# Graph max-aggregation layer followed by a mixture-of-experts feed-forward layer

A Trainium2 kernel in raw Bass, and a series of changes to it. Each change is traced through the code, then its result is given.

The kernel is a sequence of blocks in which each engine runs its own instruction stream and semaphores order the streams. The first block normalises 25 tiles of node rows, projects them, applies Relu and stores the rows in `h_dram`. The second walks 26 groups of 16 edge columns: Pool gathers rows through the indices in the two halves of `idxg`, Scalar scales them by edge weight into `run`, Vector folds a segmented running maximum and the sync engine stores it. The semaphores `s_idx`, `s_gat`, `s_scaled`, `s_fold` and `s_rst` chain these steps, while the first eight turns of the same loop, and a step right after them, also split the expert weights into high and low fp16 parts. Later blocks gather the maxima at segment ends, add their projections to the base rows, gate each row to two experts and accumulate the expert outputs into `out`.

## The inputs

The reference program's inputs, by name, type and shape:

~~~text
x: float32 [3125, 256]
src: int32 [53125]
dst: int32 [53125]
edge_weight1: float32 [53125, 1]
L0_gnn_W_pool: float32 [256, 256]
L0_gnn_b_pool: float32 [256]
L0_gnn_W_self: float32 [256, 256]
L0_gnn_b_self: float32 [256]
L0_gnn_W_neigh: float32 [256, 256]
L0_gnn_b_neigh: float32 [256]
L0_ffn_Wg: float32 [256, 8]
L0_ffn_bg: float32 [8]
L0_ffn_W1: float32 [8, 256, 1024]
L0_ffn_b1: float32 [8, 1024]
L0_ffn_W2: float32 [8, 1024, 256]
L0_ffn_b2: float32 [8, 256]
~~~

## The kernel

This version passes the check below. Parts that the changes do not touch are left out, as marked.

~~~python
import concourse.bass as bass
from concourse import mybir
from contextlib import ExitStack
F32 = mybir.dt.float32
BF16 = mybir.dt.bfloat16
F16 = mybir.dt.float16
I32 = mybir.dt.int32
U32 = mybir.dt.uint32
ALU = mybir.AluOpType
ACT = mybir.ActivationFunctionType
AX = mybir.AxisListType
P = 128
N, D = 3125, 256
KD = D // P
NT = -(-N // P)
TAIL = N - (NT - 1) * P
E = 53125
COLS = 416
ETAIL = E - (P - 1) * COLS
G = 16
GROUPS = COLS // G
NEXP, HID = 8, 1024
KH = HID // P
CAP = NT * P
MOE_TILES = (2 * N + NEXP * (P - 1)) // P
QCOLS = NEXP * NT
XW = D + NEXP
SIGN = 2000
XSCALE = 1024.0
TOP = 13
EPS = 1e-5
NEG = -3.0e38
NOWHERE = 1.0e6
PAD_DST = 8191
NG = 4
PIECES = 8
RING = 4
TURNS = MOE_TILES // RING
CREDIT = 2
def gnn_moe(nc, x, src, dst, ew, Wp, bp, Ws, bs, Wn, bn, Wg, bg, W1, b1, W2, b2, out):
    ctx = ExitStack()
    with ctx:
        def sb(name, shape, dt=F32):
            return ctx.enter_context(nc.sbuf_tensor(name, shape, dt))
        def sem(name):
            return ctx.enter_context(nc.semaphore(name))
        def sems(name, n):
            return [sem(f"{name}{i}") for i in range(n)]
        h_dram = nc.dram_tensor("h_rows", (NT * P, D), F32).ap()
        run_dram = nc.dram_tensor("running_max", (P * COLS, D), F32).ap()
        x2_dram = nc.dram_tensor("ffn_in", (NT * P, XW), F32).ap()
        w2_split = nc.dram_tensor("w2_parts", (NEXP, P, 2 * KH * D), F16).ap()
# ... lines 53 to 55 left out
        ARENA = W2_AT + NEXP * KH * D
        arena = sb("arena", [P, ARENA])
        at = [B1_AT]
        def carve(shape, dt=F32):
            n = 1
            for s in shape:
                n *= s
            words = n if dt not in (BF16, F16) else n // 2
            v = arena[:, at[0]:at[0] + words]
            at[0] += words
            if dt != F32:
                v = v.bitcast(dt)
            if len(shape) == 2:
                v = v.rearrange("p (a b) -> p a b", b=shape[1])
            elif len(shape) == 3:
                v = v.rearrange("p (a b c) -> p a b c", b=shape[1], c=shape[2])
            return v
        gath = carve([G, D])
        run = carve([2, G, D])
        iota_b = carve([P], BF16)
        oh_lo = carve([G, P], BF16)
        oh_hi = carve([G, 32], BF16)
        src_i = carve([COLS + G], I32)
        dst_i = carve([COLS], I32)
        lo_f = carve([COLS])
        hi_f = carve([COLS])
        w_e = carve([COLS])
        flag = carve([COLS])
        wsT = carve([KD, D])
        bsn_b = carve([2, D])
        idxg = carve([2, G], I32)
        firstlast = carve([2, P])
        fl_b = carve([2, P])
        newseg = carve([P])
        scanflag = carve([P])
        stT = carve([KD, P])
        carT = carve([KD, P])
        fix_i = carve([1], I32)
        fix_f = carve([4])
        WCH = KD * HID
        wst = carve([2, WCH])
        w2st = carve([2, WCH], F16)
        end_edges = at[0]
        at[0] = B1_AT
# ... lines 100 to 108 left out
        at[0] = B1_AT + G * D
        part_i = carve([COLS], I32)
        dst_f = carve([COLS])
        first_row = carve([COLS])
        MIDDLE, LATE = 2, 1
        at[0] = ARENA - (MIDDLE + LATE) * KH * D
# ... lines 115 to 128 left out
        nowhere = carve([NT])
        slot_i = carve([2, NT], I32)
        half_i = carve([2, 2, NT], I32)
        w12 = carve([2, NT])
        assert at[0] <= ARENA - LATE * KH * D
# ... lines 134 to 167 left out
        pcol = sb("pcol", [P, 1])
        eps = sb("eps", [P, 1])
        st = sb("st", [P, NT + 1, 6])
        mean = sb("mean", [P, NT + 1])
        var = sb("var", [P, NT + 1])
        rstd = sb("rstd", [P, NT + 1])
        tmp = sb("tmp", [P, NT + 1])
        deg = sb("deg", [P, NT])
        dmask = sb("dmask", [P, NT])
        dcum = sb("dcum", [P, NT])
        end_f = sb("end_f", [P, NT])
        end_i = sb("end_i", [P, NT], I32)
        ei = sb("ei", [P, 2 * NG], I32)
        wm8 = sb("wm8", [P, PIECES])
        wm = sb("wm", [P, 2])
        wm1 = sb("wm1", [1, 2])
        sc1 = sb("sc1", [1, 2, 2])
# ... lines 185 to 192 left out
        bnd = sb("bnd", [P, 4, NEXP])
        q_tok = sb("q_tok", [P, QCOLS + MOE_TILES], I32)
        zrow = sb("zrow", [P, 32])
        tl = sb("tl", [1, 4, NEXP])
        tl_i = sb("tl_i", [1, NEXP], I32)
        tab_f = sb("tab_f", [1, 3, MOE_TILES])
        tab_e = sb("tab_e", [1, MOE_TILES + RING])
        pack_f = sb("pack_f", [1, TURNS])
        packs = sb("packs", [1, TURNS], I32)
        c_tab = sb("c_tab", [1, MOE_TILES], I32)
        ps = ctx.enter_context(nc.psum_tensor("ps", [P, 8, 512], F32))
        s_memx, s_eps, s_prep = sem("x_tail_zeroed"), sem("eps_set"), sem("edge_pads_set")
# ... lines 205 to 224 left out
        def settle(eng):
            eng.sem_inc(s_past, 1)
# ... lines 227 to 230 left out
        CHUNK = NT // 5
        FIRSTS = 2 * CHUNK
# ... lines 233 to 244 left out
            dve.scalar_tensor_tensor(out=v, in0=v, scalar=1.0 / D, in1=t, op0=ALU.mult, op1=ALU.add)\
               .then_inc(ready, 1)
        def flat(t):
            return t.rearrange("p t e -> p (t e)")
        def col(t, n):
            return t[:, bass.ds(n, 1)]
        def tile_of(t, n):
            return t[:, bass.ds(n, 1), :].rearrange("p a d -> p (a d)")
        def x_tile(n):
            return xs[:, bass.ds(n, 1), 0:D].rearrange("p a d -> p (a d)")
        with nc.Block() as block:
            @block.sync
            def _(sp):
                def load(dst_ap, src_ap, s):
                    sp.dma_start(dst_ap, src_ap).then_inc(s, 16)
                for c in range(4):
                    load(xs[:, c * CHUNK:(c + 1) * CHUNK, 0:D], x_v[:, c * CHUNK:(c + 1) * CHUNK, :], s_x[c])
                sp.wait_ge(s_memx, 1)
                load(xs[:, 4 * CHUNK:NT - 1, 0:D], x_v[:, 4 * CHUNK:NT - 1, :], s_x[4])
                load(xs[0:TAIL, NT - 1, 0:D], x[(NT - 1) * P:N, :], s_x[4])
                sp.wait_ge(s_prep, 3)
                for t, a in ((src_i[:, 0:COLS], src.rearrange("(p c) -> p c", c=1)),
                             (dst_i, dst.rearrange("(p c) -> p c", c=1)), (w_e, ew)):
                    load(t[0:P - 1, :], a[0:(P - 1) * COLS, :].rearrange("(p c) o -> p (c o)", c=COLS), s_edge)
                    load(t[P - 1:P, 0:ETAIL], a[(P - 1) * COLS:E, :].rearrange("(p c) o -> p (c o)", c=ETAIL), s_edge)
                def store(n, q):
                    sp.wait_ge(s_hr, n + 1 + CREDIT)
                    sp.dma_start(tile_of(h_v, n), hr[:, q, :]).then_inc(s_hst[q], 16)
                with sp.Fori(0, NT // 2) as it:
                    for q in range(2):
                        store(it * 2 + q, q)
                store(NT - 1, 0)
                sp.wait_ge(s_hst[0], 16 * (NT // 2 + 1))
                sp.wait_ge(s_hst[1], 16 * (NT // 2))
                sp.wait_ge(s_edge, 16 * 6)
            @block.gpsimd
            def _(pool):
                pool.memset(src_i[:, :], 0).then_inc(s_prep, 1)
                pool.memset(dst_i[:, :], PAD_DST).then_inc(s_prep, 1)
                pool.memset(w_e[:, :], 0.0).then_inc(s_prep, 1)
                pool.memset(ident[:, :], 0.0).then_inc(s_memc, 1)
                pool.memset(ones[:, :], 1.0).then_inc(s_memc, 1)
                pool.memset(tri_lt[:, :], 1.0).then_inc(s_memc, 1)
                pool.memset(tri_le[:, :], 1.0).then_inc(s_memc, 1)
                pool.memset(valid[:, :], 1.0).then_inc(s_memc, 1)
                pool.wait_ge(s_memc, 5)
                pool.affine_select(out=ident[:, :], in_=ident[:, :], compare_op=ALU.not_equal, fill=1.0,
                                   base=0, pattern=[[-1, P]], channel_multiplier=1).then_inc(s_const, 1)
                pool.affine_select(out=tri_lt[:, :], in_=tri_lt[:, :], compare_op=ALU.is_gt, fill=0.0,
                                   base=0, pattern=[[1, P]], channel_multiplier=-1).then_inc(s_const, 1)
                pool.affine_select(out=tri_le[:, :], in_=tri_le[:, :], compare_op=ALU.is_ge, fill=0.0,
                                   base=0, pattern=[[1, P]], channel_multiplier=-1).then_inc(s_const, 1)
                pool.affine_select(out=valid[:, :], in_=valid[:, :], compare_op=ALU.is_ge, fill=0.0,
                                   base=N - 1, pattern=[[-P, NT]], channel_multiplier=-1).then_inc(s_const, 1)
                pool.iota(iota_r[:, :], [[1, P]], base=0, channel_multiplier=0,
                          allow_small_or_imprecise_dtypes=True).then_inc(s_const, 1)
                pool.iota(tok_f[:, :], [[P, NT]], base=0, channel_multiplier=1,
                          allow_small_or_imprecise_dtypes=True).then_inc(s_const, 1)
                pool.iota(pcol[:, :], [[0, 1]], base=-1, channel_multiplier=COLS,
                          allow_small_or_imprecise_dtypes=True).then_inc(s_const, 1)
            @block.vector
            def _(dve):
                dve.memset(xs[:, NT - 1:NT + 1, :], 0.0).then_inc(s_memx, 1)
                dve.memset(zrow[:, :], 0.0).then_inc(s_eps, 1)
                dve.memset(eps[:, :], EPS).then_inc(s_eps, 1)
                dve.sem_inc(s_xn, CREDIT)
                dve.sem_inc(s_hs, CREDIT)
                link = linker(dve)
                def stats(n):
                    dve.bn_stats(st[:, bass.ds(n, 1), :].rearrange("p a b -> p (a b)"), x_tile(n)).then_inc(s_st, 1)
                def statistics(a, b, turn):
                    dve.wait_ge(s_st, b)
                    moments(dve, link, a, b, s_var)
                    dve.wait_ge(s_std, turn)
                    dve.reciprocal(rstd[:, a:b], rstd[:, a:b]).then_inc(s_rstd, 1)
                    dve.wait_ge(s_rstd, turn)
                for c in range(2):
# ... lines 322 to 325 left out
                def norm(n, q):
                    dve.wait_ge(s_tps, n - 1 + CREDIT)
                    dve.tensor_scalar(xn[:, q, :], x_tile(n), col(mean, n), col(rstd, n),
                                      ALU.subtract, ALU.mult).then_inc(s_xn, 1)
                def bias(n, q):
# ... lines 331 to 352 left out
            def _(act):
                def load(dst_ap, src_ap):
                    act.dma_start(dst_ap, src_ap).then_inc(s_ld, 16)
                act.dma_start(w_nat[:, 0, :, :], Wp.rearrange("(c p) k -> p c k", p=P)).then_inc(s_wp, 16)
                act.dma_start(bp_b[:, :], bp.partition_broadcast(P)).then_inc(s_wp, 16)
                for i, w in ((1, Ws), (2, Wn)):
                    load(w_nat[:, i, :, :], w.rearrange("(c p) k -> p c k", p=P))
                load(bsn_b[:, 0, :], bs.partition_broadcast(P))
                load(bsn_b[:, 1, :], bn.partition_broadcast(P))
                load(wg_s[:, :, :], Wg.rearrange("(c p) k -> p c k", p=P))
                load(bg_b[:, :], bg.partition_broadcast(P))
                load(b1_n[:, :], b1.rearrange("e (c p) -> (e c) p", p=P))
                act.sem_inc(s_xT, CREDIT)
                act.sem_inc(s_hr, CREDIT)
                def evac_weight(i):
                    act.wait_ge(s_wps, i + 1)
                    wT = (wpT, wsT, wnT[:, :, :])[i]
                    act.activation(wT.rearrange("p b o -> p (b o)"), ps[:, i, :], ACT.Copy).then_inc(s_wT, 1)
                def deviations(a, b, turn):
                    act.wait_ge(s_var, turn)
                    act.activation(rstd[:, a:b], var[:, a:b], ACT.Sqrt, bias=eps[:, 0:1]).then_inc(s_std, 1)
                act.wait_ge(s_eps, 2)
                act.activation(wm[:, 0:1], eps[:, 0:1], ACT.Sqrt)
                evac_weight(0)
                deviations(0, FIRSTS, 1)
                def evac(n, q):
                    act.wait_ge(s_tps, n + 1 + CREDIT)
                    act.wait_ge(s_y, n - 1 + CREDIT)
                    act.activation(xT[:, q, :, :].rearrange("p c t -> p (c t)"), ps[:, 6 + q, 0:D],
                                   ACT.Copy).then_inc(s_xT, 1)
                def relu(it, n, q):
                    act.wait_ge(s_hs, n + 1 + CREDIT)
                    act.wait_ge(s_hst[q], 16 * it)
                    act.activation(hr[:, q, :], hs[:, q, :], ACT.Relu).then_inc(s_hr, 1)
                evac(0, 0)
                for it in turns(act, FIRSTS // 2 - 1):
                    for q in range(2):
                        evac(it * 2 + q + 1, 1 - q)
                        relu(it, it * 2 + q, q)
                deviations(FIRSTS, NT + 1, 2)
                evac_weight(1)
                evac_weight(2)
                with act.Fori(FIRSTS // 2 - 1, NT // 2) as it:
                    for q in range(2):
                        evac(it * 2 + q + 1, 1 - q)
                        relu(it, it * 2 + q, q)
                relu(NT // 2, NT - 1, 0)
            @block.tensor
            def _(pe):
# ... lines 402 to 439 left out
                product(NT - 1, 0)
        s_ep, s_idx = sem("edge_arrays_ready"), sem("group_indices_ready")
        s_gat = sems("rows_gathered", G)
        s_scaled = sem("row_scaled")
        s_fold = sem("running_max_ready")
        s_rst = sems("group_stored", 2)
        s_oh, s_cnt = sem("one_hots_ready"), sem("group_counted")
        s_bxn, s_btp, s_bxT, s_by, s_bx = (sem("base_xn"), sem("base_transposed"), sem("base_xT"),
                                           sem("base_product"), sem("base_ready"))
        s_q, s_q2, s_cb = sem("edges_vector_chain"), sem("base_vector_chain"), sem("counts_cleared")
        s_dg, s_flp, s_ct, s_cs, s_cc, s_cr = (
            sem("diagonals_ready"), sem("first_last_on_rows"), sem("carries_transposed"), sem("carries_scanned"), sem("carries_back"), sem("joined_rows_ready"))
        s_bd, s_bm = sem("b1_maxima_ready"), sem("b1_maxima_on_all")
        s_v, s_js, s_fixi = sem("first_ends_gathered"), sem("joined_rows_stored"), sem("first_end_index")
        s_dgr, s_dsum = sem("degrees_ready"), sem("degree_sums_ready")
        qn = [0]
        s_wld, s_wmx, s_wmt, s_wm1, s_wsb, s_wsc, s_whi, s_wlo = (
            sems("weights_loaded", 2), sem("row_maxima"), sem("row_maxima_turned"), sem("chunk_scale"),
            sem("chunk_scale_on_all"), sem("scale_kept"), sems("high_parts_made", 2), sems("low_parts_made", 2))
        s_wsk = sem("inverse_kept")
        PIECE = WCH // PIECES
        INDEX_AT, HIGH_AT, BASE_AT = 1, 8, 11
        WLINKS = 4
        EXPONENT = 0xFF << 23
        s_w2s, s_wq = sem("w2_parts_stored"), sem("scale_vector_chain")
        w1_p = arena[:, W1_AT:B1_AT].bitcast(F16).rearrange("p (e a k) -> p e a k", e=NEXP, a=2)
        run_v = run_dram.rearrange("(p t) d -> p t d", t=COLS)
        IOTA_H = iota_r[:, 0:32].unsqueeze(1).to_broadcast([P, G, 32])
        FIRST, LAST = 0, NEXP - 1
        def groups(eng, body, between=None):
            for it in turns(eng, NEXP):
                body(it, True)
            if between:
                between()
            with eng.Fori(NEXP, GROUPS // 2) as it:
                body(it, False)
        with nc.Block() as block:
            @block.sync
            def _(sp):
                def store_w2(it):
                    sp.wait_ge(s_wlo[1], it)
                    sp.dma_start(w2_split[bass.ds(it - 1, 1)].rearrange("e p k -> p (e k)"),
                                 w2st.rearrange("p a k -> p (a k)")).then_inc(s_w2s, 16)
                def load_weights(it, k):
                    sp.wait_ge(s_wlo[k], it)
                    w = (W1, W2)[k][bass.ds(it, 1)].rearrange("e (c p) h -> p (e c) h", p=P)
                    sp.dma_start(wst[:, k, :].rearrange("p (c h) -> p c h", c=(KD, KH)[k]), w)\
                      .then_inc(s_wld[k], 16)
                def body(it, weights):
                    for k in range(2):
                        g = it * 2 + k
                        for half in range(2):
                            sp.wait_ge(s_fold, g * G + G + (half + 1) * G // 2)
                            settle(sp)
                            if half == 1 and weights and (k == 0 or it is not LAST):
                                load_weights(it + k, 1 - k)
                            sp.dma_start(run_v[:, bass.ds(g * G + half * G // 2, G // 2), :],
                                         run[:, k, half * G // 2:(half + 1) * G // 2, :]).then_inc(s_rst[k], 16)
                        if weights and k == 0 and it is not FIRST:
                            store_w2(it)
                load_weights(0, 0)
                for it in turns(sp, LAST):
                    body(it, True)
                body(LAST, True)
                with sp.Fori(NEXP, GROUPS // 2) as it:
                    body(it, False)
                store_w2(NEXP)
                for k in range(2):
                    sp.wait_ge(s_rst[k], 32 * (GROUPS // 2))
                sp.wait_ge(s_w2s, 16 * NEXP)
            @block.gpsimd
            def _(pool):
                last_h, last_run = pool.to_reg(NT * P - 1), pool.to_reg(P * COLS - 1)
                pool.tensor_copy(idxg[:, 0, :], src_i[:, 0:G]).then_inc(s_idx, 1)
                with pool.Fori(0, GROUPS // 2) as it:
                    for k in range(2):
                        g = it * 2 + k
                        pool.wait_ge(s_idx, g + 1)
                        for s in range(G):
                            pool.wait_ge(s_scaled, g * G + s + 1)
                            settle(pool)
                            pool.indirect_dma_start(gath[:, s, :], None, h_dram,
                                                    bass.IndirectOffsetOnAxis(idxg[:, k, s:s + 1], 0),
                                                    bounds_check=last_h, oob_is_err=False)\
                                .then_inc(s_gat[s], 16)
                for k in range(2):
                    pool.wait_ge(s_rst[k], 32 * (GROUPS // 2))
                pool.wait_ge(s_fixi, 1)
                pool.indirect_dma_start(vrow[:, :], None, run_dram, bass.IndirectOffsetOnAxis(fix_i[:, 0:1], 0),
                                        bounds_check=last_run, oob_is_err=False).then_inc(s_v, 16)
                pool.wait_ge(s_cr, 1)
                pool.indirect_dma_start(run_dram, bass.IndirectOffsetOnAxis(fix_i[:, 0:1], 0), vfix[:, :], None,
                                        bounds_check=last_run, oob_is_err=False).then_inc(s_js, 16)
                pool.wait_ge(s_js, 16)
            @block.scalar
            def _(act):
                act.sem_inc(s_scaled, G)
                act.wait_ge(s_ep, 1)
                def high(e, k):
                    act.wait_ge(s_wsc, e * 2 + k + 1)
                    if k == 1:
                        act.wait_ge(s_w2s, e * 16)
                    part = w2st[:, 0, :] if k else w1_p[:, bass.ds(e, 1), 0, :].rearrange("p e k -> p (e k)")
                    act.activation(part, wst[:, k, :], ACT.Copy, scale=wsc[:, k, 0:1]).then_inc(s_whi[k], 1)
                def body(it, weights):
                    for k in range(2):
                        g = it * 2 + k
                        act.wait_ge(s_rst[k], it * 32)
                        act.wait_ge(s_fold, g * G + 1)
                        for s in range(G):
                            act.wait_ge(s_gat[s], g * 16 + 16)
                            act.activation(run[:, k, s, :], gath[:, s, :], ACT.Copy,
                                           scale=col(w_e, g * G + s)).then_inc(s_scaled, 1)
                            if s == 2:
                                act.wait_ge(s_btp, g + 1)
                                act.activation(xT[:, 0, :, :].rearrange("p c t -> p (c t)"), ps[:, 6, 0:D],
                                               ACT.Copy).then_inc(s_bxT, 1)
                            if weights and s == HIGH_AT and not (it is FIRST and k == 0):
                                high(it - 1 + k, 1 - k)
                groups(act, body, lambda: high(NEXP - 1, 1))
                act.wait_ge(s_ct, 1)
                act.activation(stT.rearrange("p c t -> p (c t)"), ps[:, 0, 0:D], ACT.Copy).then_inc(s_cc, 1)
            @block.vector
            def _(dve):
# ... lines 564 to 575 left out
                link(dve.memset(flag[:, 0:1], NEG))
                link(dve.tensor_tensor(flag[:, 1:COLS], dst_f[:, 1:COLS], dst_f[:, 0:COLS - 1], ALU.not_equal))
                link(dve.tensor_scalar(flag[:, 1:COLS], flag[:, 1:COLS], NEG, None, ALU.mult))
                link(dve.tensor_scalar(first_row[:, :], dst_f[:, :], dst_f[:, 0:1], None, ALU.is_equal))
                link(dve.tensor_reduce(fix_f[:, 0:1], first_row[:, :], AX.X, ALU.add))
                link(dve.tensor_tensor(fix_f[:, 1:2], fix_f[:, 0:1], pcol[:, :], ALU.add))
                link(dve.tensor_copy(fix_i[:, :], fix_f[:, 1:2]))
                dve.tensor_scalar(firstlast[:, 0, :], ident[:, :], dst_f[:, 0:1], None, ALU.mult).then_inc(s_dg, 1)
                dve.tensor_scalar(firstlast[:, 1, :], ident[:, :], dst_f[:, COLS - 1:COLS], None, ALU.mult)\
                   .then_inc(s_dg, 1)
                link(dve.memset(oh_lo[:, 0, :], 0.0))
# ... lines 587 to 609 left out
                def chunk_rows(it, k):
                    dve.wait_ge(s_wq, (it * 2 + k) * WLINKS + 1)
                    dve.tensor_reduce(wm[:, k:k + 1], wm8[:, :], AX.X, ALU.max).then_inc(s_wmx, 1)
                def chunk_top(it, k):
                    dve.wait_ge(s_wmt, it * 2 + k + 1)
                    dve.tensor_reduce(wm1[:, 0:1], ps[0:1, 5, 0:P], AX.X, ALU.max).then_inc(s_wq, 1)
                def chunk_floor(it, k):
                    dve.wait_ge(s_wq, (it * 2 + k) * WLINKS + 2)
                    dve.tensor_scalar(wm1[:, 1:2], wm1[:, 0:1], 2.0 ** -60, None, ALU.max).then_inc(s_wq, 1)
                def chunk_exponent(it, k):
                    dve.wait_ge(s_wq, (it * 2 + k) * WLINKS + 3)
                    dve.tensor_scalar(wm1[:, 0:1].bitcast(I32), wm1[:, 1:2].bitcast(I32), EXPONENT, None,
                                      ALU.bitwise_and).then_inc(s_wq, 1)
                def chunk_scale(it, k):
                    dve.wait_ge(s_wq, (it * 2 + k) * WLINKS + 4)
                    dve.tensor_scalar(sc1[:, k, 0:1].bitcast(I32), wm1[:, 0:1].bitcast(I32), -1.0,
                                      float((2 * 127 + TOP) << 23), ALU.mult, ALU.add).then_inc(s_wm1, 1)
                    dve.tensor_scalar(sc1[:, k, 1:2].bitcast(I32), wm1[:, 0:1].bitcast(I32), -float(TOP << 23),
                                      None, ALU.add).then_inc(s_wm1, 1)
                def chunk_keep(it, k):
# ... lines 630 to 632 left out
                def chunk_low(it, k, i):
                    if i == 0:
                        dve.wait_ge(s_whi[k], it + 1)
                    at = slice(i * PIECE, (i + 1) * PIECE)
                    part = [w2st[:, a, at] if k else w1_p[:, bass.ds(it, 1), a, at].rearrange("p e k -> p (e k)")
                            for a in range(2)]
                    last = dve.scalar_tensor_tensor(out=part[1], in0=wst[:, k, at], scalar=wsc[:, k, 0:1],
# ... lines 640 to 645 left out
                    elif s == G - 3:
                        chunk_rows(it, k)
                    elif s == G - 1:
                        chunk_top(it, k)
                def chunk_before(it, k, s):
                    if s in (0, 1, 2, 5):
                        {0: chunk_floor, 1: chunk_exponent, 2: chunk_scale, 5: chunk_keep}[s](it, k)
                    elif s >= G - PIECES:
                        chunk_low(it, k, s - (G - PIECES))
                def body(it, weights):
                    for k in range(2):
                        g = it * 2 + k
                        dve.tensor_scalar(xn[:, 0, :], x_tile(g), col(mean, g), col(rstd, g),
                                          ALU.subtract, ALU.mult).then_inc(s_bxn, 1)
                        for s in range(G):
                            dve.wait_ge(s_scaled, g * G + s + 1 + G)
                            dve.wait_ge(s_fold, g * G + s + G)
                            before = run[:, k, s - 1, :] if s else run[:, 1 - k, G - 1, :]
                            dve.scalar_tensor_tensor(out=run[:, k, s, :], in0=before,
                                                     scalar=col(flag, g * G + s), in1=run[:, k, s, :],
                                                     op0=ALU.add, op1=ALU.max).then_inc(s_fold, 1)
                            if s == INDEX_AT:
                                dve.tensor_copy(idxg[:, 1 - k, :], src_i[:, bass.ds(g * G + G, G)])\
                                   .then_inc(s_idx, 1)
                            if s == 0:
                                dve.wait_ge(s_cnt, g)
                                hi = hi_f[:, bass.ds(g * G, G)].unsqueeze(2).to_broadcast([P, G, 32])
                                dve.tensor_tensor(oh_hi, hi, IOTA_H, ALU.is_equal)
                            last = dve.tensor_scalar(oh_lo[:, s, :], iota_b[:, :], col(lo_f, g * G + s), None,
                                                     ALU.is_equal)
                            if s == G - 1:
                                last.then_inc(s_oh, 1)
                            if weights:
                                this_chunk(it, k, s)
                                if not (it is FIRST and k == 0):
                                    chunk_before(it - 1 + k, 1 - k, s)
                            if s == BASE_AT:
                                dve.wait_ge(s_by, g + 1)
                                dve.tensor_tensor(x_tile(g), x_tile(g), ps[:, 4, 0:D], ALU.add)\
                                   .then_inc(s_q2, 1)
                            if s == BASE_AT + 1:
                                dve.wait_ge(s_q2, g + 1)
                                dve.tensor_tensor(x_tile(g), x_tile(g), bsn_b[:, 0, :], ALU.add)\
                                   .then_inc(s_bx, 1)
                def last_chunk():
                    for s in range(G):
                        chunk_before(NEXP - 1, 1, s)
# ... lines 693 to 707 left out
                link(dve.tensor_scalar(bnd[:, 1, :], bnd[:, 0, :], 2.0 ** -60, None, ALU.max))
                link(dve.tensor_scalar(bnd[:, 2, :].bitcast(I32), bnd[:, 1, :].bitcast(I32), EXPONENT, None,
                                       ALU.bitwise_and))
                link(dve.tensor_scalar(sh[:, :].bitcast(I32), bnd[:, 2, :].bitcast(I32), -1.0,
                                       float((2 * 127 + TOP) << 23), ALU.mult, ALU.add))
                link(dve.tensor_scalar(bnd[:, 3, :].bitcast(I32), bnd[:, 2, :].bitcast(I32), -float(TOP << 23), None,
                                       ALU.add))
                link(dve.tensor_scalar(k1[:, :], inv1[:, :], 1.0 / XSCALE, None, ALU.mult))
# ... lines 716 to 732 left out
            def _(pe):
# ... lines 734 to 742 left out
                def spread(e, k):
                    pe.wait_ge(s_wm1, (e * 2 + k) * 2 + 2)
                    pe.matmul(ps[:, 7, 0:2], ones[0:1, :], sc1[:, k, :], start=True, stop=True).then_inc(s_wsb, 1)
                def body(it, weights):
                    for k in range(2):
# ... lines 748 to 760 left out
                        if weights:
                            pe.wait_ge(s_wmx, g + 1)
                            pe.matmul(ps[0:1, 5, 0:P], wm[:, k:k + 1], ident[:, :], start=True, stop=True)\
                              .then_inc(s_wmt, 1)
                        pe.wait_ge(s_oh, g + 1)
# ... lines 766 to 775 left out
                pe.matmul(ps[:, 3, 64:64 + NT], ones[:, :], deg[:, :], start=True, stop=True).then_inc(s_dsum, 1)
                pe.wait_ge(s_fold, COLS + G)
                for c in range(KD):
                    last = pe.transpose(ps[:, 0, c * P:(c + 1) * P], run[:, 1, G - 1, c * P:(c + 1) * P],
# ... lines 780 to 804 left out
        EARLY = NEXP - MIDDLE - LATE
        TG, TR, TT, TQ = 2, 3, 1, 0
        with nc.Block() as block:
            @block.sync
            def _(sp):
                def store_x1(n):
                    sp.wait_ge(s_x1, n + 1 + CREDIT)
                    sp.dma_start(tile_of(out_v, n), x_tile(n)).then_inc(s_x1s, 16)
                def load(d, a, s):
                    sp.dma_start(d, a).then_inc(s, 16)
                with sp.Fori(0, NT - 1) as n:
                    store_x1(n)
                sp.wait_ge(s_x1, NT + CREDIT)
                sp.dma_start(out[(NT - 1) * P:N, :], xs[0:TAIL, NT - 1, 0:D]).then_inc(s_x1s, 16)
                load(b1_s.rearrange("p e h -> p (e h)"), b1.rearrange("e h -> (e h)").partition_broadcast(P), s_w)
                load(b2_s.rearrange("p e h -> p (e h)"), b2.rearrange("e h -> (e h)").partition_broadcast(P), s_w)
                load(w2_p[:, 0:EARLY], w2_split[0:EARLY].rearrange("e p k -> p e k"), s_w)
                sp.wait_ge(s_x2k, NT + NG)
                sp.wait_ge(s_wd, 1)
                sp.dma_start(x2_v, xs[:, 0:NT, :]).then_inc(s_x2s, 16)
                sp.wait_ge(s_hf, 1)
                load(w2_p[:, EARLY:NEXP - LATE], w2_split[EARLY:NEXP - LATE].rearrange("e p k -> p e k"), s_w)
                sp.wait_ge(s_w, 64)
                sp.wait_ge(s_x2s, 16)
            @block.gpsimd
            def _(pool):
                last_row = pool.to_reg(P * COLS - 1)
                pool.memset(zeros_q, 0.0).then_inc(s_z, 1)
                def indices(n, half, count):
                    pool.wait_ge(s_ngm, n + 1)
                    settle(pool)
                    pool.tensor_copy(ei[:, half * NG:half * NG + count], end_i[:, bass.ds(n, count)])\
                        .then_inc(s_ei, 1)
                def neigh(n, u):
                    pool.wait_ge(s_ngm, n + 1)
                    settle(pool)
                    pool.indirect_dma_start(ng[:, u % NG, :], None, run_dram,
                                            bass.IndirectOffsetOnAxis(ei[:, u:u + 1], 0),
                                            bounds_check=last_row, oob_is_err=False).then_inc(s_ng[u % NG], 16)
                with pool.Fori(0, NT // (2 * NG)) as it:
                    for half in range(2):
                        n = it * 2 * NG + half * NG
                        indices(n, half, NG)
                        pool.wait_ge(s_ei, it * 2 + half + 1)
                        settle(pool)
                        for u in range(NG):
                            neigh(n + u, half * NG + u)
                indices(NT - 1, 0, 1)
                pool.wait_ge(s_ei, NT // NG + 1)
                neigh(NT - 1, 0)
                pool.iota(iota_q, [[1, QCOLS]], base=0, channel_multiplier=0,
                          allow_small_or_imprecise_dtypes=True).then_inc(s_z, 1)
            @block.scalar
            def _(act):
# ... lines 859 to 878 left out
                act.wait_ge(s_var2, 1)
                act.activation(rstd[:, 0:NT], var[:, 0:NT], ACT.Sqrt, bias=eps[:, 0:1]).then_inc(s_std2, 1)
                def evac_x2(n, u):
                    act.wait_ge(s_x2p, n + 1)
# ... lines 883 to 894 left out
            def _(dve):
                dve.sem_inc(s_x1, CREDIT)
                def add(n, q):
                    dve.wait_ge(s_ny, n + 1 + CREDIT)
                    dve.tensor_tensor(x_tile(n), x_tile(n), ps[:, 4 + q, 0:D], ALU.add).then_inc(s_x1, 1)
                    dve.wait_ge(s_x1, n + 1 + CREDIT)
                    dve.bn_stats(st[:, bass.ds(n, 1), :].rearrange("p a b -> p (a b)"), x_tile(n))\
                       .then_inc(s_nst, 1)
                with dve.Fori(0, NT // 2) as it:
# ... lines 904 to 909 left out
                dve.wait_ge(s_std2, 1)
                link(dve.reciprocal(rstd[:, 0:NT], rstd[:, 0:NT]))
                def norm(n, u):
                    dve.wait_ge(s_x2k, n + 1)
                    dve.tensor_scalar(x2_ring[:, u, :], x_tile(n), col(mean, n), col(rstd, n),
                                      ALU.subtract, ALU.mult).then_inc(s_x2, 1)
                dve.wait_ge(s_ngm, NT + NG)
# ... lines 917 to 922 left out
                def by_tile(t):
                    return t.rearrange("p (t e) -> p t e", e=NEXP)
# ... lines 925 to 1026 left out
            def _(pe):
# ... lines 1028 to 1056 left out
                def gate(n, u):
                    pe.wait_ge(s_x2T, n + 1 + NG)
                    for c in range(KD):
                        last = pe.matmul(ps[:, TG, bass.ds(n * NEXP, NEXP)], xT[:, u % 2, c, :], wg_s[:, c, :],
                                         start=(c == 0), stop=(c == KD - 1))
                    last.then_inc(s_gu, 1)
# ... lines 1063 to 1097 left out
        def over_x(*shape, dt=F32):
# ... lines 1099 to 1109 left out
            return v
        toks = over_x(RING, 2, dt=I32)
        back = over_x(2, 2, dt=I32)
        tg = over_x(RING, XW)
        tgT = over_x(2 * KD * P, dt=F16)\
# ... lines 1115 to 1121 left out
        XP, HP, GP, YP = (0, 7), 1, 3, 5
        HALF = KH // 2
        with nc.Block() as block:
            @block.gpsimd
            def _(pool):
                last_tok = pool.to_reg(N - 1)
                pool.memset(tg[:, :, :], 0.0).then_inc(s_tok0, 1)
                pool.wait_ge(s_tok0, 1)
                def gather(it, n, u):
                    c = pool.value_load(c_tab[0:1, bass.ds(n, 1)], min_val=0, max_val=QCOLS + MOE_TILES - 1)
                    pool.tensor_copy(toks[:, u, 0:1], col(q_tok, c)).then_inc(s_tok, 1)
                    pool.wait_ge(s_tok, n + 1)
                    settle(pool)
                    pool.indirect_dma_start(tg[:, u, :], None, x2_dram,
                                            bass.IndirectOffsetOnAxis(toks[:, u, 0:1], 0),
                                            bounds_check=last_tok, oob_is_err=False).then_inc(s_xg[u], 16)
                def add_rows(it, n, u):
                    pool.wait_ge(s_add[1 - u % 2], it * 32 + (u + 1) // 2 * 16)
                    pool.wait_ge(s_xg[u], it * 16 + 16)
                    settle(pool)
                    pool.tensor_copy(back[:, u % 2, 0:1], toks[:, u, 0:1]).then_inc(s_back, 1)
                    pool.wait_ge(s_back, n + 1)
                    pool.wait_ge(s_yw, n + 1 + CREDIT)
                    settle(pool)
                    pool.indirect_dma_start(out, bass.IndirectOffsetOnAxis(back[:, u % 2, 0:1], 0),
                                            yw[:, u % 2, :], None, bounds_check=last_tok, oob_is_err=False,
                                            compute_op=ALU.add).then_inc(s_add[u % 2], 16)
                for u in range(RING):
                    gather(0, u, u)
                for it in turns(pool, TURNS - 1):
                    for u in range(RING):
                        add_rows(it, it * RING + u, u)
                        gather(it + 1, it * RING + u + RING, u)
                for u in range(RING):
                    add_rows(TURNS - 1, MOE_TILES - RING + u, u)
                for q in range(2):
                    pool.wait_ge(s_add[q], MOE_TILES // 2 * 16)
# ... lines 1159 to 1173 left out
            def first_expert(eng):
                return eng.value_load(packs[0:1, 0:1], min_val=0, max_val=NEXP ** (RING + 1) - 1) & (NEXP - 1)
# ... lines 1176 to 1213 left out
            def _(dve):
                dve.sem_inc(s_xe, CREDIT)
                def low_x(it, n, u):
                    dve.wait_ge(s_xh, n + 1)
                    dve.scalar_tensor_tensor(out=tgT[:, u % 2, 1].rearrange("p c t -> p (c t)"),
                                             in0=ps[:, XP[u % 2], 0:D], scalar=XSCALE,
                                             in1=tgT[:, u % 2, 0].rearrange("p c t -> p (c t)"),
                                             op0=ALU.mult, op1=ALU.subtract).then_inc(s_xe, 1)
                def bias_h(n, q, e):
                    for half in range(2):
                        dve.wait_ge(s_hp, 2 * (n + CREDIT) + half + 1)
                        dve.wait_ge(s_gel, 2 * n)
                        b = b1_s[:, bass.ds(e, 1), half * 512:(half + 1) * 512].rearrange("p a h -> p (a h)")
                        dve.scalar_tensor_tensor(out=pre[:, half * 512:(half + 1) * 512], in0=ps[:, HP + half, :],
                                                 scalar=col(k1, e), in1=b, op0=ALU.mult, op1=ALU.add)\
                           .then_inc(s_pre, 1)
                def low_h(n, e):
                    for half in range(2):
                        dve.wait_ge(s_hh, 2 * n + half + 1)
                        part = [hidT[:, a, half * HALF:half * HALF + HALF, :].rearrange("p c t -> p (c t)")
                                for a in range(2)]
                        dve.scalar_tensor_tensor(out=part[1], in0=ps[:, GP + half, :], scalar=col(sh, e),
                                                 in1=part[0], op0=ALU.mult, op1=ALU.subtract).then_inc(s_hl, 1)
                def bias_y(it, n, u, e):
                    dve.wait_ge(s_yp, n + 1)
                    dve.wait_ge(s_yw, n - 1 + CREDIT)
                    dve.scalar_tensor_tensor(out=yb[:, u % 2, :], in0=ps[:, YP + u % 2, 0:D], scalar=col(k2, e),
                                             in1=b2_s[:, bass.ds(e, 1), :].rearrange("p a d -> p (a d)"),
                                             op0=ALU.mult, op1=ALU.add).then_inc(s_yb, 1)
                low_x(0, 0, 0)
                low_x(0, 1, 1)
                bias_h(0, 0, first_expert(dve))
                pipeline(dve, low_x, low_h, bias_h, bias_y)
            @block.tensor
            def _(pe):
# ... lines 1249 to 1257 left out
                PASSES = ((0, 0), (0, 1), (1, 0))
# ... lines 1259 to 1293 left out
_INS = ['x', 'src', 'dst', 'edge_weight1', 'L0_gnn_W_pool', 'L0_gnn_b_pool', 'L0_gnn_W_self', 'L0_gnn_b_self',
        'L0_gnn_W_neigh', 'L0_gnn_b_neigh', 'L0_ffn_Wg', 'L0_ffn_bg', 'L0_ffn_W1', 'L0_ffn_b1', 'L0_ffn_W2',
        'L0_ffn_b2']
def kernel(**inputs):
# ... lines 1298 to 1303 left out
    for name in _INS:
        a = _np.ascontiguousarray(inputs[name])
        arrays[f"in_{name}_dram"] = a
        args.append(nc.dram_tensor(f"in_{name}_dram", a.shape, _mybir.dt.from_np(a.dtype), kind="ExternalInput").ap())
    args.append(nc.dram_tensor("out_dram", (N, D), F32, kind="ExternalOutput").ap())
# ... lines 1309 to 1312 left out
~~~

## The check

Each version is built for the chip and then run in the instruction-level simulator with its race detector on. The run must end, and the outputs must be finite and agree with the reference within bounds. A version can fail by a data race (a PSUM bank conflict among them), a semaphore race, a deadlock, NaN or inf, wrong values, a read of memory that it has not written, or a refusal by the build. The simulator fills memory that was never written with NaN and refuses most reads of bytes that still belong to an earlier tile.

## Change 1, to the kernel above

~~~diff
--- before.py
+++ after.py
@@ -75,7 +75,7 @@
         iota_b = carve([P], BF16)
         oh_lo = carve([G, P], BF16)
         oh_hi = carve([G, 32], BF16)
-        src_i = carve([COLS + G], I32)
+        src_i = carve([COLS], I32)
         dst_i = carve([COLS], I32)
         lo_f = carve([COLS])
         hi_f = carve([COLS])
@@ -263,7 +263,7 @@
                 load(xs[:, 4 * CHUNK:NT - 1, 0:D], x_v[:, 4 * CHUNK:NT - 1, :], s_x[4])
                 load(xs[0:TAIL, NT - 1, 0:D], x[(NT - 1) * P:N, :], s_x[4])
                 sp.wait_ge(s_prep, 3)
-                for t, a in ((src_i[:, 0:COLS], src.rearrange("(p c) -> p c", c=1)),
+                for t, a in ((src_i, src.rearrange("(p c) -> p c", c=1)),
                              (dst_i, dst.rearrange("(p c) -> p c", c=1)), (w_e, ew)):
                     load(t[0:P - 1, :], a[0:(P - 1) * COLS, :].rearrange("(p c) o -> p (c o)", c=COLS), s_edge)
                     load(t[P - 1:P, 0:ETAIL], a[(P - 1) * COLS:E, :].rearrange("(p c) o -> p (c o)", c=ETAIL), s_edge)
@@ -372,7 +372,6 @@
                     act.wait_ge(s_var, turn)
                     act.activation(rstd[:, a:b], var[:, a:b], ACT.Sqrt, bias=eps[:, 0:1]).then_inc(s_std, 1)
                 act.wait_ge(s_eps, 2)
-                act.activation(wm[:, 0:1], eps[:, 0:1], ACT.Sqrt)
                 evac_weight(0)
                 deviations(0, FIRSTS, 1)
                 def evac(n, q):
@@ -458,7 +457,7 @@
             sem("chunk_scale_on_all"), sem("scale_kept"), sems("high_parts_made", 2), sems("low_parts_made", 2))
         s_wsk = sem("inverse_kept")
         PIECE = WCH // PIECES
-        INDEX_AT, HIGH_AT, BASE_AT = 1, 8, 11
+        HIGH_AT, BASE_AT = 8, 11
         WLINKS = 4
         EXPONENT = 0xFF << 23
         s_w2s, s_wq = sem("w2_parts_stored"), sem("scale_vector_chain")
@@ -510,10 +509,10 @@
             @block.gpsimd
             def _(pool):
                 last_h, last_run = pool.to_reg(NT * P - 1), pool.to_reg(P * COLS - 1)
-                pool.tensor_copy(idxg[:, 0, :], src_i[:, 0:G]).then_inc(s_idx, 1)
                 with pool.Fori(0, GROUPS // 2) as it:
                     for k in range(2):
                         g = it * 2 + k
+                        pool.tensor_copy(idxg[:, k, :], src_i[:, bass.ds(g * G, G)]).then_inc(s_idx, 1)
                         pool.wait_ge(s_idx, g + 1)
                         for s in range(G):
                             pool.wait_ge(s_scaled, g * G + s + 1)
@@ -664,9 +663,6 @@
                             dve.scalar_tensor_tensor(out=run[:, k, s, :], in0=before,
                                                      scalar=col(flag, g * G + s), in1=run[:, k, s, :],
                                                      op0=ALU.add, op1=ALU.max).then_inc(s_fold, 1)
-                            if s == INDEX_AT:
-                                dve.tensor_copy(idxg[:, 1 - k, :], src_i[:, bass.ds(g * G + G, G)])\
-                                   .then_inc(s_idx, 1)
                             if s == 0:
                                 dve.wait_ge(s_cnt, g)
                                 hi = hi_f[:, bass.ds(g * G, G)].unsqueeze(2).to_broadcast([P, G, 32])
~~~

The change makes Pool copy every group's indices into `idxg`, removes the Vector copies, trims `src_i` to `COLS` columns, and drops the first `Sqrt` activation into `wm`. Two things are to be checked: whether the gathers of group g - 2 have finished reading `idxg[:, k, :]` before Pool rewrites it, and whether every access to `src_i` stays inside its `COLS` columns.

Scalar seeds `s_scaled` with 16 and adds 1 per scaled row, each after `act.wait_ge(s_gat[s], g * 16 + 16)`. Pool's last gather of group g - 1 waits for `s_scaled` at 16g, which means 16(g - 1) scaled rows: all of groups 0 to g - 2. Each of those rows had its gather's full 16 increments, so the gathers have read `idxg[:, k, :]` before Pool rewrites it. Pool adds one to `s_idx` per group, so g + 1 is reached only when group g's own copy is complete.

`src_i` has 416 columns. The memset covers them all, and the loads write 416 on partitions 0 to 126 and `ETAIL`, 293, on the last. Pool reads 16 columns from 16g with g at most 25, ending at column 415. Columns 416 to 431 were read by the removed Vector copy in group 25.

`chunk_rows` writes `wm`, and PE reads it behind `pe.wait_ge(s_wmx, g + 1)`. The dropped `Sqrt` carried no increment, so no count moves.

Verdict: it passes the check.

Result: the version passed the check.

## Change 2, to the kernel above

~~~diff
--- before.py
+++ after.py
@@ -372,7 +372,7 @@
                     act.wait_ge(s_var, turn)
                     act.activation(rstd[:, a:b], var[:, a:b], ACT.Sqrt, bias=eps[:, 0:1]).then_inc(s_std, 1)
                 act.wait_ge(s_eps, 2)
-                act.activation(wm[:, 0:1], eps[:, 0:1], ACT.Sqrt)
+                act.activation(rstd[:, 0:1], eps[:, 0:1], ACT.Sqrt)
                 evac_weight(0)
                 deviations(0, FIRSTS, 1)
                 def evac(n, q):
~~~

The change sends the output of the first `Sqrt` activation to `rstd[:, 0:1]` instead of `wm[:, 0:1]`. Two things are to be checked: whether that write of `rstd[:, 0:1]` is ordered before the write of the same column in `deviations(0, FIRSTS, 1)`, and whether every reader of `rstd[:, 0:1]` sees the value derived from `var`.

`FIRSTS` is 2 * 5 = 10, so `deviations(0, FIRSTS, 1)` writes `rstd[:, 0:10]`, which includes the column that the changed activation writes. Between the two on the Scalar queue stand `evac_weight(0)`, behind `s_wps` at 1, and `act.wait_ge(s_var, turn)`, at 1. The changed activation has no `then_inc`, so no semaphore of its own carries its completion. `s_var` is passed to Vector's `moments`, which follow `dve.wait_ge(s_st, b)` on the row statistics. Neither wait says that the first write of column 0 has landed, so the two writes of `rstd` are a data race.

Vector's `statistics` waits for `s_std`, which the second write increments, then takes the reciprocal in place and waits for `s_rstd`. These accesses stand behind the value from `var`.

A chip would likely escape harm from this pair. The Trainium skill's "ScalarE: Activation LUTs" gives successive ACTIVATEs an overlap of about 93 ns, and the 512-column `evac_weight(0)` runs between these two, so on a chip the one-column write should land first.

Verdict: it fails with a data race.

Result: the version failed with a data race.

~~~text
RaceCondition: Single-core race (core 0)
WRITE(rstd) without proper synchronization with prior op WRITE(rstd) which is Activation instruction #10, but this WRITE is only synchronized with Activation instructions through #0.
Prior Instruction I-361 : ACT Activation wait:S[eps_set]>=2 out=[dt.float32@rstd_set:[[26, 128], [1, 1]]] in=[dt.float32@eps_set:[[1, 128], [1, 1]], 0, 1, 0] func=ActivationFunctionType.Sqrt 
Current Instruction I-365 : ACT Activation wait:S[variances_ready]>=1 out=[dt.float32@rstd_set:[[26, 128], [1, 10]]] in=[dt.float32@var_set:[[26, 128], [1, 10]], dt.float32@eps_set:[[1, 128], [1, 1]], 1, 0] func=ActivationFunctionType.Sqrt  update:S[deviations_ready]++1
~~~

## Change 3, to the kernel above

~~~diff
--- before.py
+++ after.py
@@ -510,7 +510,6 @@
             @block.gpsimd
             def _(pool):
                 last_h, last_run = pool.to_reg(NT * P - 1), pool.to_reg(P * COLS - 1)
-                pool.tensor_copy(idxg[:, 0, :], src_i[:, 0:G]).then_inc(s_idx, 1)
                 with pool.Fori(0, GROUPS // 2) as it:
                     for k in range(2):
                         g = it * 2 + k
~~~

The change removes the Pool copy of the first `G` columns of `src_i` into `idxg[:, 0, :]`, with its increment of `s_idx`, that stood before the loop. Two things are to be checked: whether `s_idx` can reach 1 without depending on the gathers of group 0, and whether `idxg[:, k, :]` holds group g's indices whenever `wait_ge(s_idx, g + 1)` passes.

With the first copy gone, `s_idx` is raised by Vector's copy into `idxg[:, 1 - k, :]` at `s == INDEX_AT`, that is s = 1. In group 0 Vector reaches it behind `dve.wait_ge(s_scaled, g * G + s + 1 + G)`, which asks for 17 at s = 0 and 18 at s = 1. Scalar seeds `s_scaled` with 16, so 17 needs row 0 scaled. Scalar scales row 0 after `s_gat[0]` reaches 16, and those 16 come from Pool's first gather. That gather stands behind `pool.wait_ge(s_idx, g + 1)`, which asks for 1 while `s_idx` is 0. The circle closes in group 0: Pool waits for Vector, Vector for Scalar, and Scalar for Pool.

Vector's copies read `src_i[:, bass.ds(g * G + G, G)]`, which starts at column 16, so they carry the indices of group 1 onward. Columns 0 to 15 no longer reach `idxg[:, 0, :]`, and group 0 would gather through indices it was not given. That second fault lies behind the same wait, so the deadlock is met first.

Verdict: it deadlocks.

Result: the version deadlocked.

~~~text
DeadlockException: Deadlock detected!
simulate(): machine quiescent with 52 timeline(s) still parked — deadlock:
  core 0 I-1679: parked on SemWait { wait: SyncWait { sync_type: semaphore, id: 147, ant_name: Some("row_scaled"), wait_mode: sem_ge_imm, wait_value: Some(17), wait_reg: None }, receive_overhead_ns: 11 }
  core 0 I-3479: parked on DeviceAcquire { device: Engine { engine: PE, component: WAIT_STAGE }, role: OTHER, parts: DeviceParts { mask: 65535, mode: 0 } }
  core 0 I-3479: parked on SemWait { wait: SyncWait { sync_type: semaphore, id: 155, ant_name: Some("base_xT"), wait_mode: sem_ge_imm, wait_value: Some(1), wait_reg: None }, receive_overhead_ns: 29 }
  core 0 I-3480: parked on DeviceAcquire { device: Engine { engine: PE, component: WAIT_STAGE }, role: OTHER, parts: DeviceParts { mask: 65535, mode: 0 } }
[cut]
~~~

## Change 4, to the kernel above

~~~diff
--- before.py
+++ after.py
@@ -372,7 +372,6 @@
                     act.wait_ge(s_var, turn)
                     act.activation(rstd[:, a:b], var[:, a:b], ACT.Sqrt, bias=eps[:, 0:1]).then_inc(s_std, 1)
                 act.wait_ge(s_eps, 2)
-                act.activation(wm[:, 0:1], eps[:, 0:1], ACT.Sqrt)
                 evac_weight(0)
                 deviations(0, FIRSTS, 1)
                 def evac(n, q):
~~~

The change removes the `Sqrt` activation from `eps` into `wm[:, 0:1]` that followed the wait on `s_eps` on the Scalar engine. Two things are to be checked: whether `wm[:, 0:1]` is written by `chunk_rows` before anything reads it, and whether the `Sqrt` in `deviations(0, FIRSTS, 1)` depends on nothing that the removed activation supplied.

`chunk_rows` writes `wm[:, k:k + 1]` with a `tensor_reduce` over `wm8` and adds 1 to `s_wmx`, once for each `it` and `k`. PE reads `wm[:, k:k + 1]` in its matmul with `ident` behind `pe.wait_ge(s_wmx, g + 1)`, and g is it * 2 + k. For g = 0 the count of 1 means column 0 has been reduced; for g = 1 the count of 2 means column 1 has. The read therefore takes Vector's value and needs no earlier write of `wm`.

`deviations(0, FIRSTS, 1)` reads `var[:, 0:10]` behind `s_var` at 1, and `eps[:, 0:1]` as its bias. `act.wait_ge(s_eps, 2)` stays in place, and the memsets of `zrow` and `eps` add 1 each, so 2 means `eps` is set. The removed activation carried no `then_inc`, so no count changes. The `Sqrt` table does not depend on it either: the Trainium skill's "ScalarE: Activation LUTs" says the compiler back end puts a load before every activation that needs one. Both places hold.

Verdict: it passes the check.

Result: the version passed the check.
